# A change to a kernel

A Trainium2 kernel in raw Bass. Each change is traced through the code before it is run; then its result is given, and at the end why.

## The inputs

From the reference program:

~~~python
kernel_name = 'mk_flamingo_gated_d1_seqx_r4_2958f5'
~~~

The reference program's inputs, by name, type and shape:

~~~text
x: float32 [16, 256, 256]
ctx_1024: float32 [16, 256, 256]
g_xattn: float32 [1]
g_ffn: float32 [1]
L0_xattn_igate_w: float32 [8, 768]
L0_xattn_igate_b: float32 [8]
L0_xattn_fgate_w: float32 [8, 768]
L0_xattn_fgate_b: float32 [8]
L0_xattn_ln_scale: float32 [256]
L0_ffn_gate_w: float32 [256, 8]
L0_ffn_ew1: float32 [8, 256, 512]
L0_ffn_ew2: float32 [8, 256, 512]
L0_ffn_ew3: float32 [8, 512, 256]
L0_ffn_sw1: float32 [256, 512]
L0_ffn_sw2: float32 [256, 512]
L0_ffn_sw3: float32 [512, 256]
~~~

## The kernel

This version passes the check below. Parts that the changes do not touch are left out, as marked.

~~~python
import math
from contextlib import ExitStack
import concourse.bass as bass
from concourse import mybir
F32 = mybir.dt.float32
F16 = mybir.dt.float16
BF16 = mybir.dt.bfloat16
I32 = mybir.dt.int32
U32 = mybir.dt.uint32
ALU = mybir.AluOpType
ACT = mybir.ActivationFunctionType
AX = mybir.AxisListType
P = 128
# ... lines 14 to 20 left out
def wait_from(eng, sem, value):
    if isinstance(value, int) and value <= 0:
        return
    eng.wait_ge(sem, value)
# ... lines 25 to 37 left out
def looped(eng, unroll, first, end, step):
    with eng.Fori(0, (end - first) // unroll) as i:
        for u in range(unroll):
            step(unroll * i + (first + u), (first + u) % unroll, i + (first + u) // unroll)
def within(b, lag, batches):
    return not isinstance(b, int) or 0 <= b - lag < batches
def flamingo_block(nc, x, ctx_in, g_xattn, g_ffn, igate_w, igate_b, fgate_w, fgate_b, ln_scale,
                   gate_w, ew1, ew2, ew3, sw1, sw2, sw3, out):
    B, S, D = x.shape
    NH = igate_w.shape[0]
    DH = D // NH
    VW = DH + 1
    E = gate_w.shape[1]
    HID = ew1.shape[2]
    TPB = S // P
    TT = B * TPB
# ... lines 54 to 57 left out
    assert BH == P and DH == 32 and HID == 4 * P and TPB == 2
    QK_SCALE = DH ** -0.5
    HSIDE = TPB * (NH // 2) * (DH + 1)
    KH = HID // P
    PIECE = C * HID
    PIECES = 3 * (E + 1)
    TOP = 2
    NT = (TOP * TT * P + E * (P - 1)) // P
# ... lines 66 to 71 stand in the diff
            return stack.enter_context(nc.sbuf_tensor(name, shape, dt))
        def sem(name):
            return es.enter_context(nc.semaphore(name))
        x_v = x.rearrange("b (t p) d -> p (b t) d", p=P)
        c_v = ctx_in.rearrange("b (t p) d -> p (b t) d", p=P)
        out_v = out[0:TT * P, :].rearrange("(t p) d -> p t d", p=P)
        qk = nc.dram_tensor("qk_split", [B, 2, 2, NH, DH, S], F16, kind="Internal").ap()
        slots = nc.dram_tensor("slots", [FILL * (B - 2) * P, ROW // 2], U32, kind="Internal").ap()
        slots_h = slots.bitcast(F16)
        slots_k = slots.rearrange("(k p) w -> p k w", p=P)
        am = nc.dram_tensor("gate_parts", [3, 2, BH, S], BF16, kind="Internal").ap()
        ident = sb("ident", [P, P], F32)
        ident_h = sb("ident_h", [P, P], F16)
# ... lines 85 to 90 left out
        xr = xr_w[:].bitcast(F16)
        rg = sb("rg", [P, C, E], F32)
        rg16 = sb("rg16", [P, 2, C, E], F16)
        half = sb("half", [P, TT], F32)
# ... lines 95 to 103 left out
        early = ExitStack()
        with early:
            shared_pieces = sb("shared_pieces", [P, 3, 2, PIECE], F16, early)
# ... lines 107 to 112 left out
            ks = sb("ks", [P, 2, NH, S], F16, early)
            qs = sb("qs", [P, 2, NH, S], F16, early)
            a_rows = sb("a_rows", [P, 2, NH, S], BF16, early)
            m_rows = sb("m_rows", [P, 2, NH, S], BF16, early)
            loading = ExitStack()
            with loading:
# ... lines 119 to 122 left out
                gw = sb("gw", [P, 2, 2, C, 2 * NH], F16, loading)
                gw_tmp = sb("gw_tmp", [P, C, 2 * NH], F32, loading)
                split = sb("split", [P, 4, 2, 2, C, S], F16, loading)
                g_tok = sb("g_tok", [P, TPB, 2, BH], F32, loading)
                am32 = sb("am32", [P, 2, S], F32, loading)
                am_r = sb("am_r", [P, 2, S], F32, loading)
                am_p = sb("am_p", [P, 3, 2, S], BF16, loading)
            ones, zf, zt, lf, cs, nd, en_h = (xr_w[:, k, 0:S].bitcast(F32) for k in range(7))
# ... lines 131 to 143 left out
        w16 = sb("w16", [P, PIECES, 2, PIECE], F16)
        xt = sb("xt", [P, 4, 2 * C, P], F16)
        slot_xt = sb("slot_xt", [P, 4, 2 * C, P], F16)
        slot_i = sb("slot_i", [P, TOP, TT], U32)
        tile_e = sb("tile_e", [P, NT], I32)
# ... lines 149 to 186 stand in the diff
        hid_x = [turning[:, 2 + k].rearrange("p (c s) -> p c s", s=P) for k in range(2)]
        meta = xr_w[:, :, D:ROW // 2].bitcast(F32)
        gates_ps = ps[:, 4, :].rearrange("p (t g n) -> p t g n", t=TPB, g=2)
# ... lines 190 to 202 left out
        dve_step, x_stats_done, division, residual_added = (
            sem(n) for n in ("dve_step", "x_stats_done", "division", "residual_added"))
        heads_in = [sem(f"heads_in{u}") for u in range(2)]
        arg_ready, s_ready, decay_ready, c_ready, h_ready, h_read = (
            sem(n) for n in ("arg_ready", "s_ready", "decay_ready", "c_ready", "h_ready", "h_read"))
# ... lines 208 to 214 left out
        row_normal, row_hi, row_lo = sem("row_normal"), sem("row_hi"), sem("row_lo")
# ... lines 216 to 226 left out
        piece_hi, piece_lo = sem("piece_hi"), sem("piece_lo")
        up1, up2, silu, hid_ready, hid_hi, hid_lo, down_done = (
            sem(n) for n in ("up1", "up2", "silu", "hid_ready", "hid_hi", "hid_lo", "down_done"))
        y_ready, y_out = sem("y_ready"), sem("y_out")
# ... lines 231 to 233 left out
        def _(sp):
# ... lines 235 to 264 left out
            def load_piece(src, slot):
                sp.dma_start(stage[:, slot], src).then_inc(stage_in[slot], 16)
            def expert_piece(e, m):
                w, chunks = ((ew1, C), (ew2, C), (ew3, KH))[m]
                return w[at(e)].rearrange("e (c p) n -> p (e c) n", c=chunks)
            sw_pieces = [w.rearrange("(c p) n -> p c n", p=P) for w in (sw1, sw2, sw3)]
            for k in range(2):
                load_piece(sw_pieces[k], k)
# ... lines 273 to 277 left out
            def turn_rows(b, u):
                sp.wait_ge(row_lo, b + 1)
                if not isinstance(b, int) or b > 1:
                    sp.wait_ge(logits_done, TPB * (b - 1))
                sp.sem_inc(turn_order, 1)
                for t in range(TPB):
                    sp.dma_start_transpose(slot_xt[:, 2 * u + t],
                                           xr[:, at(TPB * b + t), 0:2 * D].rearrange("p o d -> p (o d)")
                                           ).then_inc(row_turned[2 * u + t], 16)
            def turn_pair(m, q, last_use=None):
                if not isinstance(m, int) or m > 1:
                    sp.wait_ge(up2, 2 * m - 2)
                    sp.sem_inc(turn_order, 1)
                for t in range(TPB):
                    sp.dma_start_transpose(xt[:, 2 * q + t],
                                           xr[:, at(TPB * m + t), 0:2 * D].rearrange("p o d -> p (o d)")
                                           ).then_inc(xt_in[2 * q + t], 16)
# ... lines 295 to 300 stand in the diff
                    load_piece(sw_pieces[2], 0)
                if 2 < b < 5:
                    sp.wait_ge(piece_lo, b - 1)
                    load_piece(expert_piece(0, b - 3), b % 2)
# ... lines 305 to 311 stand in the diff
            for b in range(B - 2, B):
# ... lines 313 to 332 stand in the diff
                wait_from(sp, up2, TT + k - 3)
                sp.sem_inc(turn_order, 1)
                sp.dma_start_transpose(slot_xt[:, u], slots_h[at(P * k, P), 0:2 * D]).then_inc(slot_xt_in[u], 16)
            def turn_hid(k, u):
                sp.wait_ge(hid_lo, TT + k + 1)
                sp.sem_inc(turn_order, 1)
                if not isinstance(k, int) or k > 1:
                    sp.wait_ge(down_done, TT + k - 1)
                sp.sem_inc(turn_order, 1)
# ... lines 342 to 348 stand in the diff
            for k in range(4):
                turn_and_load(k, k, 0)
            looped(sp, 4, 4, NT - 7, turn_and_load)
            for k in range(NT - 7, NT - 4):
                turn_and_load(k, k % 4, k // 4)
            for k in range(NT - 4, NT):
                turn_hid(k, k)
            for p in range(2):
                sp.wait_ge(added[p], 16 * ((NT + 1 - p) // 2))
        @block.gpsimd
        def _(pool):
            order = Steps(pool, pool_step)
            order.then(nc.gpsimd.memset(ident[:], 0.0))
            order.then(nc.gpsimd.affine_select(out=ident[:], in_=ident[:], compare_op=ALU.not_equal, fill=1.0,
# ... lines 363 to 365 left out
            order.then(nc.gpsimd.affine_select(out=causal[:], in_=causal[:], compare_op=ALU.is_ge, fill=MASKED,
# ... lines 367 to 370 left out
            order.then(nc.gpsimd.affine_select(out=earlier[:], in_=earlier[:], compare_op=ALU.is_ge, fill=0.0,
# ... lines 372 to 374 left out
            nc.gpsimd.iota(pad_row[:, D + E:D + E + 1].bitcast(I32), pattern=[[0, 1]], base=TT * P,
                           channel_multiplier=1).then_inc(pad_set, 1)
            order.then(nc.gpsimd.memset(meta, 0.0))
            nc.gpsimd.iota(xr_w[:, :, D + E:D + E + 1].bitcast(I32), pattern=[[P, TT], [0, 1]], base=0,
                           channel_multiplier=1).then_inc(meta_set, 1)
            nc.gpsimd.memset(eps[:], LN_EPS)
            nc.gpsimd.memset(half[:], -0.5).then_inc(half_set, 1)
# ... lines 382 to 390 left out
            def reciprocal_root(n, tiles):
                pool.wait_ge(var_ready, n)
                nc.gpsimd.tensor_tensor(rstd[:, tiles], small[:, 6, tiles], half[:, tiles], ALU.pow).then_inc(rstd_ready, 1)
# ... lines 394 to 397 left out
            def scale(b, slot):
# ... lines 399 to 402 left out
                nc.gpsimd.tensor_tensor(h_scale[:, slot], h_scale[:, slot], half[:, 0:TPB], ALU.pow).then_inc(h_std, 1)
                pool.wait_ge(h_std, b + 1)
                nc.gpsimd.tensor_tensor(h_shift[:, slot], h_shift[:, slot], h_scale[:, slot], ALU.mult).then_inc(h_rstd, 1)
            def residual(b, slot):
# ... lines 407 to 411 left out
                nc.gpsimd.tensor_tensor(x_n, x_n, h_n, ALU.add).then_inc(residual_added, 1)
            def x1_factors(b, slot):
# ... lines 414 to 418 left out
                nc.gpsimd.tensor_tensor(x1_scale[:, slot], x1_scale[:, slot], half[:, 0:TPB], ALU.pow).then_inc(x1_std, 1)
                pool.wait_ge(x1_std, b + 1)
                nc.gpsimd.tensor_tensor(x1_shift[:, slot], x1_shift[:, slot], x1_scale[:, slot], ALU.mult).then_inc(x1_rstd, 1)
            def row_low(b, slot):
                pool.wait_ge(row_hi, b + 1)
                rows = xr[:, at(TPB * b, TPB)]
                nc.gpsimd.tensor_tensor(rows[:, :, D:2 * D], xn[:, slot], rows[:, :, 0:D], ALU.subtract).then_inc(row_lo, 1)
# ... lines 426 to 436 left out
            looped(pool, 2, 4, B, finish)
            for b in range(B, B + 4):
                finish(b, b % 2, 0)
# ... lines 440 to 445 stand in the diff
            order.then(nc.gpsimd.iota(pairs_i[:], pattern=[[16, (NT + 1) // 2], [0, 2]], base=-16, channel_multiplier=0))
            order.then(nc.gpsimd.tensor_copy(pairs_f[:], pairs_i[:]))
            nc.gpsimd.memset(ones_t[:], 1.0).then_inc(numbers, 1)
# ... lines 449 to 452 left out
            for k in range(TOP):
# ... lines 454 to 459 left out
            def add_rows(k, u, i):
                pool.wait_ge(ye_ready, k + 1)
                if not isinstance(k, int) or k > 2:
                    earlier_adds = pool.value_load(adds_before[0:1, at(k)], min_val=16, max_val=16 * NT)
# ... lines 464 to 473 left out
            looped(pool, 4, 4, NT - 3, add_rows)
            for k in range(NT - 3, NT):
                add_rows(k, k % 4, k // 4)
        @block.scalar
        def _(act):
# ... lines 479 to 491 left out
            def high(b, u, i):
# ... lines 493 to 496 left out
                nc.scalar.activation(split[:, u % 4, 0, 0], ps[:, p], ACT.Copy).then_inc(hi_ready, 1)
                act.wait_ge(k_tr, b + 1)
                nc.scalar.activation(split[:, u % 4, 1, 0], ps[:, 2 + p], ACT.Copy).then_inc(hi_ready, 1)
                act.wait_ge(c_in[u], 16 * i + 16)
                nc.scalar.activation(v_ext[:, at(TPB * b, TPB), :, 0:DH],
                                     c_raw[:, u].rearrange("p t (h d) -> p t h d", h=NH), ACT.Copy).then_inc(v_ready, 1)
                if not isinstance(b, int) or b > 0:
# ... lines 504 to 522 left out
            def normal_rows(b, slot):
                act.wait_ge(x1_rstd, b + 1)
                wait_from(act, row_lo, b - 1)
                for t in range(TPB):
                    last = nc.scalar.activation(xn[:, slot, t], xs[:, at(TPB * b + t)].rearrange("p o d -> p (o d)"),
                                                ACT.Identity, bias=x1_shift[:, slot, t:t + 1],
                                                scale=x1_scale[:, slot, t:t + 1])
                last.then_inc(row_normal, 1)
                act.wait_ge(row_normal, b + 1)
                nc.scalar.activation(xr[:, at(TPB * b, TPB), 0:D], xn[:, slot], ACT.Copy).then_inc(row_hi, 1)
            def piece_high(k, slot, turn):
                act.wait_ge(stage_in[slot], 16 * turn + 16)
                piece = shared_pieces[:, k, 0] if isinstance(k, int) and k < 3 else w16[:, at(k), 0].rearrange(
                    "p o n -> p (o n)")
                nc.scalar.activation(piece, stage[:, slot], ACT.Copy, scale=W_SCALE).then_inc(piece_hi, 1)
            def decays_and_normal(b, u, i):
                for pair in range(NH // 2):
                    decays(NH // 2 * b + pair, pair % 2)
                    if pair == 1 and within(b, 4, B):
                        normal_rows(b - 4, u)
                    if pair == 2 and within(b, 2, B):
                        normal_heads(b - 2, u)
                if isinstance(b, int) and 1 <= b < 4:
                    piece_high(b - 1, (b - 1) % 2, (b - 1) // 2)
            for b in range(6):
                decays_and_normal(b, b % 2, 0)
            looped(act, 2, 6, B, decays_and_normal)
            def gate_silu(n, p):
# ... lines 551 to 560 stand in the diff
                e = act.value_load(tile_e[0:1, at(k)], min_val=0, max_val=E - 1)
                act.wait_ge(down_done, TT + k + 1)
                act.wait_ge(slot_meta_in[u], 16 * i + 16)
                if isinstance(k, int) and k == 0:
                    act.wait_ge(y_out, 16 * B)
                if not isinstance(k, int) or k > 1:
                    act.wait_ge(added[u % 2], 32 * i + 16 * (u // 2))
                nc.scalar.activation(y[:, u % 2], ps[:, 4 + u % 2, 0:D], ACT.Copy,
                                     scale=slot_meta[:, u, 0:E].bitcast(F32)[:, at(e)]).then_inc(ye_ready, 1)
                if ahead:
# ... lines 571 to 596 stand in the diff
                if not isinstance(k, int) or k > 1:
                    act.wait_ge(hid_turned[u % 2], 32 * i + 16 * (u // 2))
                nc.scalar.activation(hid_s[u % 2][:, 0:HID], hid[:], ACT.Copy).then_inc(hid_hi, 1)
            def expert_step(k, u, i):
                gate_silu(TT + k, u % 2)
                split_high(k, u, i)
                if not isinstance(k, int) or k > 1:
                    expert_y(k - 2, (u - 2) % 4, i if u > 1 else i - 1, True)
            act.wait_ge(piece_lo, PIECES)
            act.wait_ge(scattered, 16 * TOP * TT)
# ... lines 607 to 610 left out
            looped(act, 4, 4, NT - 3, expert_step)
            for k in range(NT - 3, NT):
                expert_step(k, k % 4, k // 4)
            for k in range(NT - 2, NT):
                expert_y(k, k % 4, k // 4, False)
        @block.vector
        def _(dve):
            order = Steps(dve, dve_step)
            def layer_stats(tiles):
# ... lines 620 to 622 left out
                nc.vector.tensor_tensor(s[:, 1], me, mo, ALU.subtract)
# ... lines 624 to 628 left out
            def gate_weights():
# ... lines 630 to 636 left out
                nc.vector.tensor_tensor(gw[:, :, 1], gw_sum[:], gw[:, :, 0], ALU.subtract).then_inc(gw_ready, 1)
# ... lines 638 to 642 left out
            for first, end in ((0, B // 2), (B // 2, B)):
                looped(dve, 4, first, end, x_stats)
# ... lines 645 to 648 left out
            def queries(b, u, i):
                p = u % 2
                wait_from(dve, q_tr, b - 1)
                for t in range(TPB):
                    n = TPB * b + t
                    last = nc.vector.tensor_scalar(qn[:, p, t], xs[:, at(n)].rearrange("p o d -> p (o d)"),
                                                   mean[:, at(n)], rstd[:, at(n)], ALU.subtract, ALU.mult)
                last.then_inc(qn_ready, 1)
            def low(b, u, i):
                p = u % 2
                for w in range(2):
                    dve.wait_ge(hi_ready, 2 * b + w + 1)
                    nc.vector.tensor_tensor(split[:, u, w, 1].rearrange("p c s -> p (c s)"), ps[:, 2 * w + p],
                                            split[:, u, w, 0].rearrange("p c s -> p (c s)"),
                                            ALU.subtract).then_inc(lo_ready, 1)
# ... lines 664 to 670 left out
            looped(dve, 4, 4, B - 4, queries_and_low)
# ... lines 672 to 684 left out
            ig, fg = ps[:, 5, 0:S], ps[:, 5, S:2 * S]
# ... lines 686 to 689 left out
            order.then(nc.vector.tensor_tensor(lf[:], zf[:], zt[:], ALU.subtract))
            order.then(nc.vector.tensor_tensor_scan(cs[:], ones[:], lf[:], 0.0, ALU.mult, ALU.add))
            order.then(nc.vector.tensor_tensor(am32[:, 1], ig, cs[:], ALU.subtract))
# ... lines 693 to 695 left out
            order.then(nc.vector.tensor_tensor(am_r[:], am32[:], am_p[:, 0], ALU.subtract))
            order.then(nc.vector.tensor_copy(am_p[:, 1], am_r[:]))
            order.then(nc.vector.tensor_tensor(am32[:], am_r[:], am_p[:, 1], ALU.subtract))
# ... lines 699 to 701 left out
            nc.vector.tensor_scalar(en[:].rearrange("p t n -> p (t n)"), ps[:, 6, 0:S], DEN_EPS, None,
# ... lines 703 to 708 left out
            def mix(n, pair, j):
                q = pair % 2
                if j == 0:
                    dve.wait_ge(decay_ready, n + 1)
                    wait_from(dve, h_ready, n - 3)
# ... lines 714 to 716 left out
            def divide(b, slot, side, part):
# ... lines 718 to 720 left out
                if part == 0:
                    dve.wait_ge(h_ready, 2 * (m + 1))
# ... lines 723 to 732 left out
                else:
# ... lines 734 to 736 left out
                    if not isinstance(b, int) or b > 1:
                        dve.wait_ge(residual_added, b - 1)
# ... lines 739 to 750 left out
            def residual_stats(b, slot, t):
                if t == 0:
                    dve.wait_ge(residual_added, b + 1)
                    wait_from(dve, x1_mv_ready, b - 1)
                done = nc.vector.bn_stats(x1_bn[:, slot, t], xs[:, at(TPB * b + t)].rearrange("p o d -> p (o d)"))
                if t == TPB - 1:
                    done.then_inc(x1_stats, 1)
# ... lines 758 to 761 left out
            def piece_low(k, slot):
                dve.wait_ge(piece_hi, k + 1)
                w = shared_pieces[:, k] if isinstance(k, int) and k < 3 else w16[:, at(k)].rearrange("p o g n -> p (o g) n")
                nc.vector.scalar_tensor_tensor(w[:, 1], stage[:, slot], W_SCALE, w[:, 0], ALU.mult,
                                               ALU.subtract).then_inc(piece_lo, 1)
            def mix_and_finish(b, u, i):
                for k in range(NH):
                    if k == 1 and within(b, 2, B):
                        dve.wait_ge(h_read, 2 * (b - 1))
                    if k == 2 and within(b, 2, B):
                        dve.wait_ge(h_stats, b - 1)
                    if k == 7 and within(b, 3, B):
                        dve.wait_ge(x1_stats, b - 2)
                        wait_from(dve, x1_rstd, b - 4)
                    if within(b, 0, B):
                        mix(NH // 2 * b + k // 2, k // 2, k % 2)
                    if within(b, 1, B):
                        divide(b - 1, 1 - u, k // 4, k % 4)
                    if within(b, 2, B):
                        if k == 1:
                            head_stats(b - 2, u)
                        if k == 2:
                            head_mean_var(b - 2, u)
                    if within(b, 3, B):
                        if k == 3:
                            residual_stats(b - 3, 1 - u, 0)
                        if k == 5:
                            residual_stats(b - 3, 1 - u, 1)
                        if k == 7:
# ... lines 791 to 800 stand in the diff
            by_expert = lambda a: a.unsqueeze(1).broadcast_to([P, TT, E])
            def pick(k, values, best):
                order.then(nc.vector.tensor_reduce(top[:, best], values[:], AX.X, ALU.max))
                order.then(nc.vector.tensor_tensor(tmp[:], values[:], by_tile(top[:, best]), ALU.is_equal))
                order.then(nc.vector.tensor_tensor(tmp[:], tmp[:], by_expert(rev[:]), ALU.mult))
                order.then(nc.vector.tensor_reduce(top[:, 2], tmp[:], AX.X, ALU.max))
                order.then(nc.vector.tensor_tensor(hot[:, k], tmp[:], by_tile(top[:, 2]), ALU.is_equal))
            def read_logits():
                dve.wait_ge(logits_done, TT)
                dve.wait_ge(numbers, 1)
                lg_t = lg[:].rearrange("p (b t) e -> p b t e", t=TPB)
# ... lines 812 to 816 left out
            def first_choice():
                read_logits()
                pick(0, lg, 0)
                order.then(nc.vector.scalar_tensor_tensor(lg[:], hot[:, 0], -3e38, lg[:], ALU.mult, ALU.add))
            def second_choice():
                pick(1, lg, 1)
                nc.vector.tensor_tensor(hot_b[:], hot[:, 0], hot[:, 1], ALU.add).then_inc(hot_ready, 1)
                nc.vector.tensor_tensor(top[:, 3], top[:, 1], top[:, 0], ALU.subtract).then_inc(gap_ready, 1)
            def softmax_weights():
                dve.wait_ge(gap_exp, 1)
                order.then(nc.vector.tensor_scalar(top[:, 5], top[:, 4], 1.0, None, ALU.add))
                order.then(nc.vector.reciprocal(top[:, 6], top[:, 5]))
                order.then(nc.vector.tensor_scalar(top[:, 6], top[:, 6], gains[:, 1:2], None, ALU.mult))
                order.then(nc.vector.tensor_tensor(top[:, 7], top[:, 4], top[:, 6], ALU.mult))
            def expert_weights():
                order.then(nc.vector.tensor_tensor(tmp[:], hot[:, 0], by_tile(top[:, 6]), ALU.mult))
                order.then(nc.vector.tensor_tensor(pos[:], hot[:, 1], by_tile(top[:, 7]), ALU.mult))
                dve.wait_ge(meta_set, 1)
                nc.vector.tensor_tensor(meta[:, :, 0:E], tmp[:], pos[:], ALU.add).then_inc(meta_set, 1)
            def routing_ranks():
# ... lines 837 to 839 left out
                for e in range(E):
                    last = nc.vector.tensor_tensor_scan(cum[:, :, e], ones_t[:], totals[:, :, e], 0.0, ALU.mult, ALU.add)
                order.then(last)
                order.then(nc.vector.tensor_tensor(pos[:], cum[:], totals, ALU.subtract))
                order.then(nc.vector.tensor_tensor(pos[:], pos[:], before, ALU.add))
            def expert_starts():
                order.then(nc.vector.tensor_tensor(fill[:], cum[:, TT - 1, :].unsqueeze(2).broadcast_to([P, E, TT]),
                                                   thresh[:].unsqueeze(1).broadcast_to([P, E, TT]), ALU.is_gt))
                order.then(nc.vector.tensor_reduce(per_e[:, 0], fill[:], AX.X, ALU.add))
                order.then(nc.vector.tensor_tensor_scan(per_e[:, 1], ones_t[:, 0:E], per_e[:, 0], 0.0, ALU.mult, ALU.add))
                order.then(nc.vector.tensor_tensor(per_e[:, 2], per_e[:, 1], per_e[:, 0], ALU.subtract))
                order.then(nc.vector.tensor_scalar(per_e[:, 3], per_e[:, 2], float(P), None, ALU.mult))
                order.then(nc.vector.tensor_tensor(pos[:], pos[:], by_expert(per_e[:, 3]), ALU.add))
            def pick_slot(k):
                order.then(nc.vector.tensor_tensor(tmp[:], pos[:], hot[:, k], ALU.mult))
                order.then(nc.vector.tensor_reduce(slot_f[:, k], tmp[:], AX.X, ALU.add))
            def both_slots():
                pick_slot(0)
                pick_slot(1)
                nc.vector.tensor_copy(slot_i[:], slot_f[:]).then_inc(routed, 1)
            def routing_tiles():
                order.then(nc.vector.tensor_tensor(past[:], count_f[:].unsqueeze(2).broadcast_to([P, NT, E]),
                                                   per_e[:, 1].unsqueeze(1).broadcast_to([P, NT, E]), ALU.is_ge))
                order.then(nc.vector.tensor_reduce(tile_f[:], past[:], AX.X, ALU.add))
                order.then(nc.vector.tensor_scalar(tile_f[:], tile_f[:], float(E - 1), None, ALU.min))
                nc.vector.tensor_copy(tile_e[:], tile_f[:]).then_inc(routed, 1)
                order.then(nc.vector.tensor_tensor(past[:], past[:], per_e[:, 0].unsqueeze(1).broadcast_to([P, NT, E]),
                                                   ALU.mult))
                order.then(nc.vector.tensor_reduce(first_f[:, 0], past[:], AX.X, ALU.add))
                nc.vector.tensor_tensor(first_f[:, 1], first_f[:, 0], count_f[:], ALU.is_equal)
                order.then(nc.vector.tensor_scalar(first_f[:, 2], count_f[:], per_e[:, 1, E - 1:E], None, ALU.is_ge))
                order.then(nc.vector.tensor_tensor(first_f[:, 0], first_f[:, 1], first_f[:, 2], ALU.max))
                nc.vector.scalar_tensor_tensor(adds_before[:], first_f[:, 0], 16.0, pairs_f[:, 1:NT + 1], ALU.mult,
                                               ALU.add).then_inc(routed, 1)
            def hid_product(n, p):
                dve.wait_ge(silu, n + 1)
# ... lines 876 to 919 stand in the diff
                nc.vector.tensor_tensor(hid_s[u % 2][:, HID:2 * HID], hid[:], hid_s[u % 2][:, 0:HID],
                                        ALU.subtract).then_inc(hid_lo, 1)
# ... lines 922 to 929 stand in the diff
            for k in range(NT - 3, NT):
                expert_step(k, k % 4, k // 4)
        @block.tensor
        def _(pe):
# ... lines 934 to 949 left out
            def turn(b, u, i):
                p = u % 2
                wait_from(pe, lo_ready, 2 * b - 2)
                for done, src, bank in ((q_tr, qn[:, p], p), (k_tr, c_raw[:, u], 2 + p)):
# ... lines 954 to 957 left out
                    for t in range(TPB):
                        for c in range(C):
                            last = nc.tensor.transpose(ps[:, bank, S * c + P * t:S * c + P * (t + 1)],
                                                       src[:, t, P * c:P * (c + 1)], ident[:])
                    last.then_inc(done, 1)
                if not isinstance(b, int) or b > 0:
# ... lines 964 to 967 left out
            for g in range(2):
                for t in range(TPB):
                    last = nc.tensor.transpose(ps[:, 5, S * g + P * t:S * g + P * (t + 1)], g_tok[:, t, g, :], ident[:])
# ... lines 971 to 981 left out
            def exponents(b, u, turn, pair):
# ... lines 983 to 986 left out
                for j in range(2):
                    h = 2 * pair + j
                    bank = ps[:, 2 * q + j]
                    nc.tensor.matmul(bank[:, 0:S], a_rows[:, u, h, 0:P], m_rows[:, u, h, :], start=True, stop=False,
                                     skip_group_check=True)
                    nc.tensor.matmul(bank[:, S:S + P], a_rows[:, u, h, P:S], m_rows[:, u, h, P:S], start=False,
# ... lines 993 to 997 left out
            def scores(b, u, pair):
                n = NH // 2 * b + pair
                for j in range(2):
                    h = 2 * pair + j
                    wait_from(pe, c_ready, 2 * n - 1 + j)
                    nc.tensor.matmul(ps[:, 4 + j, 0:S], ks[:, u, h, 0:P], qs[:, u, h, :], start=True, stop=True)
                    nc.tensor.matmul(ps[:, 4 + j, S:S + P], ks[:, u, h, P:S], qs[:, u, h, P:S], start=True,
                                     stop=True).then_inc(s_ready, 1)
            def heads(b, pair, logits_of=None):
# ... lines 1007 to 1021 left out
                last.then_inc(h_ready, 1)
            def logits(b, slot, turn, t):
                pe.wait_ge(row_turned[2 * slot + t], 16 * turn + 16)
                if isinstance(b, int) and b == 0:
                    pe.wait_ge(rg_ready, 1)
                terms = [(c, a, g) for c in range(C) for a, g in SPLIT]
                for k, (c, a, g) in enumerate(terms):
                    last = nc.tensor.matmul(ps[:, 6 + t, at(LOGITS + E * b, E)], slot_xt[:, 2 * slot + t, C * a + c],
# ... lines 1030 to 1036 stand in the diff
                        exponents(*ahead)
                    if pair >= 2 or not first:
                        heads(b if pair >= 2 else b - 1, (pair - 2) % (NH // 2), done)
                    if ahead:
# ... lines 1041 to 1047 left out
                for u in range(2):
                    attend(2 * i + u, u, i)
            attend(B - 2, 0, B // 2 - 1)
            attend(B - 1, 1, B // 2 - 1, last=True)
# ... lines 1052 to 1058 stand in the diff
            def ranks():
                pe.wait_ge(hot_ready, 1)
                nc.tensor.matmul(ps[:, 4, 0:TT * E], earlier[:], hot_b[:].rearrange("p t e -> p (t e)"), start=True,
                                 stop=True)
                nc.tensor.matmul(ps[:, 4, TT * E:2 * TT * E], ones_b[:], hot_b[:].rearrange("p t e -> p (t e)"), start=True,
                                 stop=True).then_inc(ranks_done, 1)
            def up_pair(n, p, q, w):
                wait_from(pe, hid_ready, n - 1)
                for m, done in ((0, up1), (1, up2)):
                    for jj in range(2):
                        j = 2 * p + jj
                        terms = [(c, a, g) for c in range(C) for a, g in ((0, 0), (1, 0), (0, 1))]
                        for k, (c, a, g) in enumerate(terms):
                            last = nc.tensor.matmul(ps[:, 2 * m + p, S * jj:S * (jj + 1)],
                                                    w[m][:, g, HID * c + P * j:HID * c + P * (j + 1)],
                                                    xt[:, 2 * q:2 * q + 2, C * a + c],
                                                    start=k == 0, stop=k == len(terms) - 1)
                    last.then_inc(done, 1)
            def down_pair(n, p, w):
                pe.wait_ge(hid_lo, n + 1)
                terms = [(jj, a, g) for jj in range(2) for a, g in SPLIT]
                for t in range(TPB):
# ... lines 1081 to 1087 stand in the diff
            def up(n, p, piece, x_t):
                wait_from(pe, hid_ready, n - 1)
                for m, done in ((0, up1), (1, up2)):
                    terms = [(c, a, g) for c in range(C) for a, g in SPLIT]
                    for k, (c, a, g) in enumerate(terms):
                        w = w16[:, at(piece + m), g, HID * c:HID * (c + 1)].rearrange("p o n -> p (o n)")
                        last = nc.tensor.matmul(ps[:, 2 * m + p], x_t[:, D * a + P * c:D * a + P * (c + 1)], w,
                                                start=k == 0, stop=k == len(terms) - 1)
                    last.then_inc(done, 1)
            def down(n, piece, h_t, bank=5):
                terms = [(c, a, g) for c in range(KH) for a, g in SPLIT]
                for k, (c, a, g) in enumerate(terms):
                    w = w16[:, at(piece + 2), g, D * c:D * (c + 1)].rearrange("p o n -> p (o n)")
                    last = nc.tensor.matmul(ps[:, bank, 0:D], h_t[:, HID * a + P * c:HID * a + P * (c + 1)], w,
                                            start=k == 0, stop=k == len(terms) - 1)
                last.then_inc(down_done, 1)
# ... lines 1104 to 1110 left out
            sw = [shared_pieces[:, k] for k in range(3)]
            def shared_step(n, u, i):
                m, p, q = 2 * i + u // 2, u % 2, u // 2
                if p == 0:
# ... lines 1115 to 1135 stand in the diff
                pe.reg_load(expert_of[u], tile_e[0:1, at(k)])
            def pieces_of(u):
                return 3 + 3 * pe.snap(expert_of[u], min_val=0, max_val=E - 1)
            def expert_step(k, u, i):
# ... lines 1140 to 1147 stand in the diff
                    down_expert(k - 2, (u - 2) % 4, i if u > 1 else i - 1, pieces_of((u - 2) % 4))
            pe.wait_ge(routed, 2)
            load_expert(0, 0)
            pe.wait_ge(piece_lo, PIECES)
            for k in range(4):
                expert_step(k, k, 0)
            looped(pe, 4, 4, NT - 3, expert_step)
            for k in range(NT - 3, NT):
                expert_step(k, k % 4, k // 4)
            for k in range(NT - 2, NT):
# ... lines 1158 to 1161 left out
def kernel(**inputs):
# ... lines 1163 to 1168 left out
    for name in _INS:
        a = _np.ascontiguousarray(inputs[name])
        arrays[f"in_{name}_dram"] = a
        args.append(nc.dram_tensor(f"in_{name}_dram", a.shape, _mybir.dt.from_np(a.dtype), kind="ExternalInput").ap())
    b, s, d = inputs['x'].shape
# ... lines 1174 to 1177 left out
~~~

## The check

Each version is built for the chip and then run in the instruction-level simulator with its race detector on. The run must end, and the outputs must be finite and agree with the reference within bounds. A version can fail by a data race, a semaphore race, a deadlock, NaN or inf, wrong values, a read of memory that it has not written, or a refusal by the build. The simulator fills memory that was never written with NaN and refuses most reads of bytes that still belong to an earlier tile.

## Change 1, to the kernel above

~~~diff
--- before.py
+++ after.py
@@ -66,6 +66,8 @@
     FILL = -(-NT // (B - 2))
     ROW = 2 * D + 32
     LOGITS = 272
+    LAG = 5
+    FIRST = 6
     es = ExitStack()
     with es:
         def sb(name, shape, dt, stack=es):
@@ -149,38 +151,36 @@
         adds_before = sb("adds_before", [P, NT], I32)
         act_g = sb("act_g", [P, HID], F32)
         hid = sb("hid", [P, HID], F32)
-        hid_t = sb("hid_t", [P, 2, HID], F16)
+        hid_t = sb("hid_t", [P, 2, 2, HID], F16)
         y = sb("y", [P, 2, D], F32)
-        routing = ExitStack()
-        with routing:
-            lg = sb("lg", [P, TT, E], F32, routing)
-            hot = sb("hot", [P, TOP, TT, E], BF16, routing)
-            hot_b = sb("hot_b", [P, TT, E], BF16, routing)
-            pos = sb("pos", [P, TT, E], F32, routing)
-            spare = w16[:, PIECES - 3:PIECES].rearrange("p k g n -> p (k g n)").bitcast(F32)
-            room = [0]
-            def scratch(shape):
-                size = math.prod(shape)
-                flat = spare[:, room[0]:room[0] + size]
-                room[0] += size
-                return flat if len(shape) == 1 else flat.rearrange(
-                    "p (a b) -> p a b" , b=shape[1])
-            cum = scratch([TT, E])
-            top = scratch([8, TT])
-            slot_f = scratch([TOP, TT])
-            per_e = scratch([4, E])
-            past = scratch([NT * E // 2]).bitcast(BF16).rearrange("p (n e) -> p n e", e=E)
-            tile_f = scratch([NT])
-            count_i = scratch([NT]).bitcast(I32)
-            count_f = scratch([NT])
-            pairs_i = scratch([NT + 1]).bitcast(I32)
-            pairs_f = scratch([NT + 1])
-            first_f = scratch([3, NT])
-            rev = scratch([E])
-            thresh = scratch([TT])
-            ones_t = scratch([TT])
-            tmp = scratch([TT * E]).rearrange("p (t e) -> p t e", e=E)
-            fill = lg[:].rearrange("p t e -> p (t e)").rearrange("p (e t) -> p e t", e=E)
+        spare = w16[:, PIECES - 3:PIECES].rearrange("p k g n -> p (k g n)").bitcast(F32)
+        room = [0]
+        def scratch(shape):
+            size = math.prod(shape)
+            flat = spare[:, room[0]:room[0] + size]
+            room[0] += size
+            return flat if len(shape) == 1 else flat.rearrange(
+                "p (a b) -> p a b" , b=shape[1])
+        cum = scratch([TT, E])
+        lg = scratch([TT, E])
+        pos = scratch([TT, E])
+        hot = scratch([TOP * TT * E // 2]).bitcast(BF16).rearrange("p (k t e) -> p k t e", k=TOP, e=E)
+        hot_b = scratch([TT * E // 2]).bitcast(BF16).rearrange("p (t e) -> p t e", e=E)
+        top = scratch([8, TT])
+        slot_f = scratch([TOP, TT])
+        per_e = scratch([4, E])
+        past = scratch([NT * E // 2]).bitcast(BF16).rearrange("p (n e) -> p n e", e=E)
+        tile_f = scratch([NT])
+        count_i = scratch([NT]).bitcast(I32)
+        count_f = scratch([NT])
+        pairs_i = scratch([NT + 1]).bitcast(I32)
+        pairs_f = scratch([NT + 1])
+        first_f = scratch([3, NT])
+        rev = scratch([E])
+        thresh = scratch([TT])
+        ones_t = scratch([TT])
+        tmp = scratch([TT * E]).rearrange("p (t e) -> p t e", e=E)
+        fill = lg[:].rearrange("p t e -> p (t e)").rearrange("p (e t) -> p e t", e=E)
         slot_meta = sb("slot_meta", [P, 4, ROW // 2 - D], U32)
         turning = stage[:].rearrange("p k n -> p (k n)").bitcast(F16).rearrange("p (k n) -> p k n", k=4)
         hid_s = [turning[:, k] for k in range(2)]
@@ -295,6 +295,8 @@
             sp.wait_ge(pad_set, 1)
             for b in range(2, 6):
                 load_heads(b, b % 2, b // 2)
+                if b == 5:
+                    turn_rows(0, 0)
                 fill_slots(b)
                 if b == 2:
                     sp.wait_ge(piece_lo, 1)
@@ -305,7 +307,7 @@
             def load_and_turn(b, u, i):
                 load_heads(b, u, i)
                 fill_slots(b)
-                turn_rows(b - 6, u)
+                turn_rows(b - LAG, (u - LAG) % 2)
             for b in range(6, 8):
                 load_and_turn(b, b % 2, b // 2)
             looped(sp, 2, 8, B - 2, load_and_turn)
@@ -313,20 +315,24 @@
                 load_and_turn(b, b % 2, b // 2)
             for m in range(2):
                 turn_pair(m, m)
-            for b in range(B - 6, B):
+            for b in range(B - LAG, B - 2):
                 turn_rows(b, b % 2)
+            turn_pair(2, 0)
+            turn_rows(B - 2, 0)
+            turn_pair(3, 1)
+            turn_rows(B - 1, 1)
             def store_shared(m):
                 sp.wait_ge(y_ready, m + 1)
                 sp.dma_start(out_v[:, at(TPB * m, TPB)], y[:]).then_inc(y_out, 16)
-            def next_piece(n):
-                if n < PIECES - 4:
-                    sp.wait_ge(piece_lo, n + 3)
-                    load_piece(expert_piece((n + 1) // 3, (n + 1) % 3), n % 2)
-            for n in range(1, TT - 1):
+            def next_piece(k):
+                sp.wait_ge(piece_lo, k - 1)
+                load_piece(expert_piece((k - 3) // 3, (k - 3) % 3), k % 2)
+            for n in range(4, TT):
                 if n % 2 == 0:
-                    store_shared(n // 2 - 1)
-                next_piece(n)
-                if n % 2 == 1 and n // 2 + 2 < B:
+                    store_shared(n // 2 - 2)
+                if 6 <= n <= PIECES:
+                    next_piece(n - 1)
+                if n % 2 == 1 and 3 < n // 2 + 2 < B:
                     turn_pair(n // 2 + 2, n // 2 % 2)
             sp.wait_ge(scattered, 16 * TOP * TT)
             def load_rows(k, u, i):
@@ -342,7 +348,8 @@
                 sp.dma_start_transpose(hid_x[u % 2], hid_s[u % 2]).then_inc(hid_turned[u % 2], 16)
             for k in range(4):
                 load_rows(k, k, 0)
-            store_shared(B - 1)
+            for m in range(B - 2, B):
+                store_shared(m)
             def turn_and_load(k, u, i):
                 turn_hid(k, u)
                 load_rows(k + 4, u, i + 1)
@@ -440,6 +447,7 @@
             def number(dst, columns, pattern, base):
                 order.then(nc.gpsimd.iota(count_i[:, 0:columns], pattern=pattern, base=base, channel_multiplier=0))
                 order.then(nc.gpsimd.tensor_copy(dst, count_i[:, 0:columns]))
+            pool.wait_ge(row_lo, B)
             number(rev[:], E, [[-1, E]], E)
             number(thresh[:], TT, [[P, TT]], 0)
             number(count_f[:], NT, [[1, NT]], 0)
@@ -551,10 +559,10 @@
                 act.wait_ge(up1, n + 1)
                 wait_from(act, hid_ready, n)
                 nc.scalar.activation(act_g[:], ps[:, p], ACT.Silu, scale=1.0 / W_SCALE).then_inc(silu, 1)
-            def hid_high(n):
+            def hid_high(n, p):
                 act.wait_ge(hid_ready, n + 1)
-                wait_from(act, down_done, n)
-                nc.scalar.activation(hid_t[:, 0], hid[:], ACT.Copy).then_inc(hid_hi, 1)
+                wait_from(act, down_done, n - 1)
+                nc.scalar.activation(hid_t[:, p, 0], hid[:], ACT.Copy).then_inc(hid_hi, 1)
             def load_meta(k, u):
                 act.dma_start(slot_meta[:, u], slots[at(P * k, P), D:ROW // 2]).then_inc(slot_meta_in[u], 16)
             def expert_y(k, u, i, ahead=True):
@@ -571,26 +579,25 @@
                     load_meta(k + 2, (u + 2) % 4)
             def shared_step(n, p, i):
                 gate_silu(n, p)
-                hid_high(n)
-                if not isinstance(n, int) or 1 <= n < PIECES - 2:
-                    piece_high(n + 2, p, i + 1)
+                hid_high(n, p)
+                if not isinstance(n, int) or FIRST <= n < PIECES + 3:
+                    piece_high(n - 3, 1 - p, i - 2 + p)
             normal_rows(B - 4, 0)
             normal_heads(B - 2, 0)
+            normal_rows(B - 3, 1)
             act.wait_ge(h_ready, NH // 2 * B)
             shared_step(0, 0, 0)
             normal_heads(B - 1, 1)
-            normal_rows(B - 3, 1)
+            normal_rows(B - 2, 0)
+            shared_step(1, 1, 0)
+            normal_rows(B - 1, 1)
             act.wait_ge(residual_added, B)
-            shared_step(1, 1, 0)
-            normal_rows(B - 2, 0)
-            shared_step(2, 0, 1)
-            normal_rows(B - 1, 1)
-            for n in range(3, 7):
+            for n in range(2, 7):
                 shared_step(n, n % 2, n // 2)
             act.wait_ge(gap_ready, 1)
             nc.scalar.activation(top[:, 4], top[:, 3], ACT.Exp, scale=1.0 / W_SCALE).then_inc(gap_exp, 1)
-            looped(act, 2, 7, PIECES - 2, shared_step)
-            for n in range(PIECES - 2, TT):
+            looped(act, 2, 7, PIECES + 2, shared_step)
+            for n in range(PIECES + 2, TT):
                 shared_step(n, n % 2, n // 2)
             def split_high(k, u, i):
                 act.wait_ge(hid_ready, TT + k + 1)
@@ -791,10 +798,11 @@
                             residual_mean_var(b - 3, 1 - u)
                 if isinstance(b, int) and 1 <= b < 4:
                     piece_low(b - 1, (b - 1) % 2)
+            mix_and_finish(0, 0, 0)
             dve.wait_ge(rg_in, 16 * C)
             order.then(nc.vector.tensor_scalar(rg16[:, 0], rg[:], W_SCALE, None, ALU.mult))
             nc.vector.scalar_tensor_tensor(rg16[:, 1], rg[:], W_SCALE, rg16[:, 0], ALU.mult, ALU.subtract).then_inc(rg_ready, 1)
-            for b in range(4):
+            for b in range(1, 4):
                 mix_and_finish(b, b % 2, b // 2)
             looped(dve, 2, 4, B, mix_and_finish)
             by_tile = lambda a: a.unsqueeze(2).broadcast_to([P, TT, E])
@@ -876,44 +884,41 @@
                 dve.wait_ge(up2, n + 1)
                 wait_from(dve, hid_lo, n)
                 nc.vector.tensor_tensor(hid[:], act_g[:], ps[:, 2 + p], ALU.mult).then_inc(hid_ready, 1)
-            def hid_low(n):
+            def hid_low(n, p):
                 dve.wait_ge(hid_hi, n + 1)
-                nc.vector.tensor_tensor(hid_t[:, 1], hid[:], hid_t[:, 0], ALU.subtract).then_inc(hid_lo, 1)
+                nc.vector.tensor_tensor(hid_t[:, p, 1], hid[:], hid_t[:, p, 0], ALU.subtract).then_inc(hid_lo, 1)
             def shared_y(m):
                 dve.wait_ge(down_done, TPB * m + TPB)
                 wait_from(dve, y_out, 16 * m)
                 nc.vector.scalar_tensor_tensor(y[:], ps[:, 5].rearrange("p (t d) -> p t d", t=TPB), gains[:, 1:2],
                                                xs[:, at(TPB * m, TPB)], ALU.mult, ALU.add).then_inc(y_ready, 1)
             def shared_step(n, p, half, between=None):
+                if p == 0 and (not isinstance(n, int) or n >= 4):
+                    shared_y(half - 2)
                 hid_product(n, p)
-                if p == 0 and (not isinstance(n, int) or n > 0):
-                    shared_y(half - 1)
-                hid_low(n)
-                if not isinstance(n, int) or 1 <= n < PIECES - 2:
-                    if isinstance(n, int) and n == 1:
-                        dve.wait_ge(residual_added, B)
-                        dve.wait_ge(h_ready, NH // 2 * B)
-                    piece_low(n + 2, p)
+                hid_low(n, p)
+                if not isinstance(n, int) or FIRST <= n < PIECES + 3:
+                    piece_low(n - 3, 1 - p)
                 if between:
                     between()
             mix_and_finish(B, 0, 0)
+            mix_and_finish(B + 1, 1, 0)
             shared_step(0, 0, 0)
-            mix_and_finish(B + 1, 1, 0)
             shared_step(1, 1, 0)
             mix_and_finish(B + 2, 0, 0)
             shared_step(2, 0, 1)
             shared_step(3, 1, 1)
-            shared_step(4, 0, 2, first_choice)
-            shared_step(5, 1, 2, second_choice)
-            shared_step(6, 0, 3, routing_ranks)
-            shared_step(7, 1, 3, expert_starts)
-            shared_step(8, 0, 4, both_slots)
-            shared_step(9, 1, 4, softmax_weights)
-            shared_step(10, 0, 5, expert_weights)
-            shared_step(11, 1, 5, routing_tiles)
-            shared_step(12, 0, 6)
-            looped(dve, 2, 13, PIECES - 2, shared_step)
-            for n in range(PIECES - 2, TT):
+            shared_step(4, 0, 2)
+            shared_step(5, 1, 2, first_choice)
+            shared_step(6, 0, 3, second_choice)
+            shared_step(7, 1, 3, routing_ranks)
+            shared_step(8, 0, 4, expert_starts)
+            shared_step(9, 1, 4, both_slots)
+            shared_step(10, 0, 5, softmax_weights)
+            shared_step(11, 1, 5, expert_weights)
+            shared_step(12, 0, 6, routing_tiles)
+            looped(dve, 2, 13, PIECES + 2, shared_step)
+            for n in range(PIECES + 2, TT):
                 shared_step(n, n % 2, n // 2)
             def split_low(k, u):
                 dve.wait_ge(hid_hi, TT + k + 1)
@@ -922,8 +927,8 @@
             def expert_step(k, u, i):
                 hid_product(TT + k, u % 2)
                 split_low(k, u)
-                if isinstance(k, int) and k == 0:
-                    shared_y(B - 1)
+                if isinstance(k, int) and k < 3 and k % 2 == 0:
+                    shared_y(B - 2 + k // 2)
             for k in range(4):
                 expert_step(k, k, 0)
             looped(dve, 4, 4, NT - 3, expert_step)
@@ -1030,7 +1035,7 @@
                                             rg16[:, g, c, :], start=k == 0, stop=k == len(terms) - 1)
                 last.then_inc(logits_done, 1)
             def attend(b, u, i, first=False, last=False):
-                done = (b - 6, u, i - 3) if not isinstance(b, int) or b > 5 else None
+                done = (b - LAG, 1 - u, i - 3 + u) if not isinstance(b, int) or b >= LAG else None
                 for pair in range(NH // 2):
                     ahead = (b, u, i, pair + 1) if pair < NH // 2 - 1 else None if last else (b + 1, 1 - u, i + u, 0)
                     if ahead:
@@ -1052,7 +1057,7 @@
             for pair in (2, 3):
                 heads(B - 1, pair)
             def late_logits(b):
-                if b == B - 6:
+                if b == B - LAG:
                     pe.wait_ge(h_read, 2 * B)
                 for t in range(TPB):
                     logits(b, b % 2, b // 2, t)
@@ -1081,7 +1086,7 @@
                     for k, (jj, a, g) in enumerate(terms):
                         j = 2 * p + jj
                         last = nc.tensor.matmul(ps[:, 5, D * t:D * (t + 1)],
-                                                hid_t[:, a, S * jj + P * t:S * jj + P * (t + 1)],
+                                                hid_t[:, p, a, S * jj + P * t:S * jj + P * (t + 1)],
                                                 w[2][:, g, D * j:D * (j + 1)], start=p == 0 and t == 0 and k == 0,
                                                 stop=p == 1 and k == len(terms) - 1, skip_group_check=True)
                 last.then_inc(down_done, 1)
@@ -1115,21 +1120,24 @@
                     for t in range(TPB):
                         pe.wait_ge(xt_in[2 * q + t], 16 * i + 16)
                 up_pair(n, p, q, sw)
-                if not isinstance(n, int) or n > 0:
-                    if p == 1:
-                        wait_from(pe, y_ready, m)
-                    down_pair(n - 1, 1 - p, sw)
+                if not isinstance(n, int) or n > 1:
+                    if p == 0:
+                        wait_from(pe, y_ready, m - 1)
+                    down_pair(n - 2, p, sw)
             pe.wait_ge(piece_lo, 3)
-            for n in range(4):
-                shared_step(n, n, 0)
-                if n < 3:
-                    late_logits(B - 6 + n)
-            for n in range(4, 8):
-                if n < 7:
-                    late_logits(B - 7 + n)
+            late_logits(B - 5)
+            shared_step(0, 0, 0)
+            late_logits(B - 4)
+            shared_step(1, 1, 0)
+            late_logits(B - 3)
+            shared_step(2, 2, 0)
+            late_logits(B - 2)
+            shared_step(3, 3, 0)
+            shared_step(4, 0, 1)
+            late_logits(B - 1)
+            for n in range(5, 8):
                 shared_step(n, n % 4, 1)
-                if n == 6:
-                    ranks()
+            ranks()
             looped(pe, 4, 8, TT, shared_step)
             expert_of = [pe.alloc_register(f"expert_of{u}") for u in range(4)]
             def load_expert(k, u):
@@ -1140,8 +1148,10 @@
                 up_expert(k, u, i, pieces_of(u))
                 if not isinstance(k, int) or k < NT - 1:
                     load_expert(k + 1, (u + 1) % 4)
-                if isinstance(k, int) and k == 0:
-                    down_pair(TT - 1, 1, sw)
+                if isinstance(k, int) and k < 2:
+                    if k == 0:
+                        pe.wait_ge(y_ready, B - 1)
+                    down_pair(TT - 2 + k, k, sw)
                 elif not isinstance(k, int) or k > 1:
                     if isinstance(k, int) and k == 3:
                         pe.wait_ge(y_ready, B)
~~~

### Trace

1. Hunks in order.
- LAG = 5, FIRST = 6 are new constants.
- `hid_t` becomes [P, 2, 2, HID] F16 (2 KiB more). `lg`, `hot`, `hot_b` and `pos` leave their own SBUF for `spare`, the last three slots of `w16`.
- sp: `turn_rows(0, 0)` at b == 5; `turn_rows(b - LAG, (u - LAG) % 2)`; the tail interleaves `turn_pair(2, 0)` and `turn_pair(3, 1)`; `next_piece` and `store_shared` move later; two stores follow `load_rows`.
- pool: `pool.wait_ge(row_lo, B)` before the number tables.
- act: `hid_high` with parity and `down_done` lag; `piece_high(n - 3, 1 - p, i - 2 + p)`; `normal_rows` reordered; loop bounds PIECES + 2.
- dve: `mix_and_finish(0)` before `rg16`; `hid_low` parity; `shared_y(half - 2)` first; `piece_low(n - 3, 1 - p)`; routing steps one later.
- pe: `done` with LAG; `down_pair(n - 2, p)`; `late_logits` order; `ranks` after step 7; the tail downs at k = 0, 1.

2. Sizes. P = 128, DH = 32, BH = 128, TPB = 2, S = 256, C·S = 512 from `ps[:, p]`, so C = 2, D = 256, NH = 8, B = 16, TT = 32. HID = 512, PIECE = 1024. `meta` holds E columns plus an index in 16 words, and LOGITS + E·B ≤ 512 gives E ≤ 15; E = 8 is likely, PIECES = 27. Spare is 3·2·1024 F16 = 3072 fp32. Scratch with E = 8, NT = (8192 + 1016)//128 = 71: cum, lg, pos 768; hot 256; hot_b 128; top 256; slot_f 64; per_e 32; past 284; tile_f, count_i, count_f 213; pairs 144; first_f 213; rev 8; thresh, ones_t 64; tmp 256. The sum is 2686, inside 3072. `scratch` returns 2D only for two-dimensional shapes; `hot` is flat and rearranged to four dims. `lg[:]`, `hot[:, k]` work on views. 8 is even, so the halves are exact. SBUF growth is 2 KiB against removal of about 4.6 KiB.

3. When is spare overwritten by real pieces? Slots PIECES−3..PIECES−1 = 24..26 are written by `piece_high(n - 3)` at n = 27, 28, 29 on act and `piece_low` on dve. Step routing ends at dve n = 12. Pool users: `number` tables before, and `scattered` work uses `slot_i`, `meta`, and not scratch as far as printed. `adds_before` is separate. PE reads `hot_b` in `ranks` after step 7; dve's `routing_ranks` (its lines partly omitted) uses `ranks_done`. The `Exp` on act reads top after n = 6. All precede n = 27: act's n = 27 waits `hid_ready` 28, which dve increments after step 12, so reads are done. First writes to spare: w16 memory at addresses allocated after the `early` stack closes. Does w16 overlay early buffers? The `with early` closes before w16, so w16 aliases `shared_pieces`, ks, qs or others; the exact overlap depends on omitted allocations. w16 is 27·4 KiB = 108 KiB; shared_pieces is 12 KiB, at the start, thus aliases w16 slots 0..2. Indeed k<3 pieces live in shared_pieces, and PIECES slots include 0..2. Yet only slots 3.. get used by experts (`3 + 3 * ...`), so 0..2 alias shared_pieces deliberately.

4. Do spare slots alias live early buffers? Slots 24..26 lie at 96–108 KiB from the start. Early contents: shared 12; omitted lines; ks 8, qs 8, a_rows 8, m_rows 8; loading with split 32 KiB, g_tok 4, am32 2, and so on. Old code already wrote `number` tables to spare; now `pool.wait_ge(row_lo, B)` is added, which pool itself increments in its last `row_low`. That implies they come after attention, so pool order is fixed. What ties lg's writes? dve `first_choice` at n = 5, following `h_ready` waits. `divide` for B − 1 waits `h_ready` 2·(m+1) up to its end, so attention matmuls are finished. Old `piece_low` waited `residual_added` B and `h_ready` NH//2·B; both are gone on dve. Yet act and dve expert pieces begin at n = 6.

5. Does act keep its guards? `act.wait_ge(h_ready, NH // 2 * B)` precedes shared_step 0, and `act.wait_ge(residual_added, B)` precedes step 2. dve's `piece_low(3)` waits `piece_hi` 4, incremented by act after those waits; so dve is ordered transitively.

6. Act order: is `act.wait_ge(residual_added, B)` placed after `normal_rows(B - 1, 1)` consistent? `normal_rows(B − 1)` waits `x1_rstd` B, which needs `residual_mean_var(B − 1)`, in dve `mix_and_finish(B + 2)` (b − 3). dve runs that after shared_step 1, so needs act's `silu` 1 and 2 and `hid_hi` 2: act's steps 0 and 1 precede. `normal_rows(B − 2)`, placed after act step 0 and `normal_heads(B − 1)`, needs x1_rstd B − 1, from `mix_and_finish(B + 1)`, which dve now runs before step 0. Does `mix_and_finish(B + 1)` need something act issues later? It does `divide` not (b − 1 = B out), `head_stats(B − 1)` at k = 1 waiting `h_read` 2(B) (by dve's divide lines or omitted), `h_stats` B; and residual stats of B − 2, waiting `residual_added` B − 1, which pool makes from `normal_heads(B − 2)` by act: before step 0. At k = 7, waits `x1_stats` B − 1 and `x1_rstd` B − 3, pool. Good. `normal_rows(B − 3)` before step 0 needs x1_rstd B − 2 from `mix_and_finish(B)` (residual B − 3): issued earlier, needing heads B − 3. `wait_from(act, row_lo, b - 1)` for B − 3 needs row_lo B − 4, pool after row_hi B − 4: earlier. Good. `normal_heads(B − 1)` needs h_rstd B, pool `scale(B − 1)`; `finish` order on pool omitted but steps lag is unchanged; pool `finish(B + 3)` order unchanged.

7. Pool's order: finish(b) probably holds scale(b − 2?), residual, x1_factors, row_low by lag. If x1_factors(B − 3) shared a finish with something following row_low or residual(B − 1), an old order existed: act order was rows(B−4), heads(B−2), step0, heads(B−1), rows(B−3), ... The new order differs only by moving rows(B − 3) before heads(B − 1). Pool's x1_factors(B − 3) might sit behind residual(B − 1), which waits for heads(B − 1), after step 0 on act. In the steady loop, act does normal_rows(b − 4) then normal_heads(b − 2) in iteration b; at b = B + 1 that is rows(B − 3) then heads(B − 1). So the new order is the steady pattern's own, which pool must already serve.

8. PE: step 0 requires xt pair 0. sp issues `turn_pair(0)`, `turn_pair(1)`, before `turn_rows(B−5..B−3)`; then `turn_pair(2, 0)`: `wait up2 ≥ 2m − 2 = 2`. PE order: late_logits(B − 5), step 0, logits(B − 4), step 1, logits(B − 3), step 2, .... up2 = 2 after step 1, PE step 1 needs logits(B − 4): turned before in sp. Good. turn_rows(B − 5): waits row_lo B − 4 and logits_done 2(B − 6): in-loop logits cover up to b − 5 = B − 6 at b = B − 1, i.e. logits_done = 2(B − 5). Good. turn_rows(B − 4): logits_done 2(B − 5), row_lo B − 3; fine. turn_rows(B − 3) slot 1: needs logits_done 2(B − 4) = after late_logits(B − 5), and row_lo B − 2, from rows(B − 3), on act before step 0. late_logits(B − 3) follows step 1 on PE. Does anything before it need it? no. turn_pair(2): up2 2, made. turn_rows(B − 2): row_lo B − 1, rows(B − 2) on act after step 0: fine; logits_done 2(B − 3) done on PE after step 0. PE logits(B − 2) after step 2. turn_pair(3, 1): up2 ≥ 4 needs PE step 3, after logits(B − 2). PE steps 2, 3 use pair 1; step 2's up waits hid_ready 1, step 3's hid_ready 2; dve supplies. Step 4 uses pair 2, then logits(B − 1): turn_rows(B − 1) is behind turn_pair(3), fine. Step 3's `down_pair(1, 1)` waits hid_lo 2.

9. xt overwriting: pair m goes to q = m % 2, last used by pair m − 2, whose steps are 2m − 4, 2m − 3; up2 ≥ 2m − 2 covers n = 2m − 3. Good. In the loop, turn_pair(n // 2 + 2) for odd n with n//2 + 2 > 3: n = 5 gives 4. The last, n // 2 + 2 < 16, n = 27 gives 15. Pair data xr row m: who guarantees row_lo B? turn_rows waited, sp order. Good. Does slot_xt's turned data complete? PE waits `row_turned`.

10. row_turned turn counts: logits(b − 5, 1 − u, i − 3 + u): b = 6 (u 0, i 3): block 1, slot 1, turn 0: correct. b = 5 (u 1, i 2): block 0, slot 0, turn 0. b = 7: block 2, slot 0, turn 1: correct. attend is called from a loop whose unprinted head may be int peels; with `not isinstance` b the loop must begin at ≥ 5; old required ≥ 6, so fine. sp: `turn_rows(b − 5, (u − 5) % 2)` = 1 − u. b = 6 → block 1, slot 1. `not isinstance(b) or b > 1`: b = 2 waits logits_done 2: logits(0) occurs at attend(5). Good.

11. Is a one-batch-tighter lag deadlocked? sp at b: turn_rows(b − 5) waits row_lo b − 4 and blocks load_heads(b + 1). rows(b − 5) happen in act iteration b − 1, which needs x1 factors from dve iteration b − 2; heads loaded are b. Needs PE attend up to b − 1 finished-ish, whose heads are loaded and whose `done` is logits(b − 6). exponents ahead at end of attend(b − 1) needs block b: loaded already. dve iteration b − 2 residual (b − 5); act iteration b − 1: `pair == 1` rows(b − 5), needing decays of b − 1. Pool row_low within its finish, whose lag is unprinted; pool's row_low might follow something in the same finish for a later block, but rows it serves are produced by act in the same iteration as heads(b − 3). Mid attend(b): logits(b − 5) needed after row_lo b − 4. Head loads for b + 1 need then finish before attend(b)'s last pair; turn lands first. Pool position: scale(b−3) before act heads; dve iteration b − 1 k = 2 gives it, fed by heads of block b − 3 and behind dve's wait for heads of block b − 2. All inside what is loaded. At b = 5: load_heads(5), then turn_rows(0): row_lo 1, act iteration 4, no dependence on load 6. `load_piece` after it at b = 5: `b < 5` so none. But fill_slots and the `stage` pieces: expert_piece(0, b − 3) at b = 3, 4 load pieces 3 and 4: slots 1, 0. Good.

12. Piece slots. Pieces 0,1,2 in slots 0,1,0; piece 3 slot 1 after piece_lo 2 (b=3), piece 4 slot 0 after piece_lo 3. Steps n ≥ 6 convert k = n − 3 = 3.. at slot 1 − p: n = 6, p 0, slot 1, turn i − 2 + p = 1: stage_in[1] ≥ 32 : pieces 1, 3. Good. n = 7: slot 0, turn 3 − 2 + 1 = 2: 48: pieces 0, 2, 4. n = 8: slot 1, turn 2: piece 5. In looped act with first 7, unroll 2: p = (7 + u) % 2, i = n // 2: correct. sp next_piece(n − 1): n = 6 loads piece 5 after piece_lo 4: slot 1. Correct; expert index (5 − 3)//3 = 0, m = 2. Last n = 27 gives piece 26. piece_high range to n = 29 → 26. act loop 7..28 even count 22; range(29, 32) handles 29 (< 30). Good. dve 13..28: 16. `piece_low` symbolic in loops: n − 3 ≥ 10.

13. sp blocking: n = 6 store_shared(1) waits y_ready 2, then piece_lo 4 (dve n = 6). shared_y(1) runs at dve n = 6 head. turn_pair(4) at n = 5: up2 ≥ 6, PE step 5. Store at n = 4: y_ready 1, from dve n = 4 after down_done 2. PE down_pair(1) is in step 3. Good. dve n = 6: shared_y(1) needs down_done 4: down_pair(3) in PE step 5, before step 6. PE step 5 up waits hid_ready 4. Fine. y rewriting waits y_out 16·m.

14. Bank 5 guard: down_pair(n − 2) p = 0 for pair m − 1 waits y_ready m − 1. n = 4: down_pair(2), waits y_ready 1: dve's n = 4 shared_y(0), before hid_product(4). PE did up of step 4 first; up waits hid_ready 3. No cycle. hid_t parity: hid_high(n) waits down_done n − 1, i.e. down(n − 2) done: act n = 4 needs down(2) in PE step 4, which needs dve shared_y(0). Good. hid itself: dve waits hid_lo n; act reads hid for hid_hi before hid_low.

15. `up(n)` banks: 2m + p, guarded hid_ready n − 1. Banks 0–3 at step 0: attention exponents finished; late_logits(B − 5) precedes with h_read 2B. h_read 2B precedes dve step 0 anyway. Banks 4 and 5 in step 2's down: scores consumed by c_ready, needed for heads done, h_ready. ps bank 4 for ranks: hot_ready by dve n = 6. PE: step 7 precedes `ranks`; its up waits hid_ready 6, n = 5's; its down_pair(5, 1) waits hid_lo 6. dve n = 7 `routing_ranks` waits ranks after its hid_low(7), which needs act step 7, PE step 7 done. No cycle. Logits: first_choice at n = 5 waits logits_done TT, PE logits(B − 1) after step 4: no dependence on dve n = 5's end. up of step 5 follows. Fine.

16. gap_ready on act after step 6: dve second_choice at n = 6 gives it; softmax at n = 10 waits gap_exp. Exp uses top in spare. `numbers` in read_logits: pool after row_lo B: pool's own finish, needs rows(B − 1) by act before step 2. Good. Bank 6/7 read hazards: logits banks 6, 7 read at n = 5 and PE writes elsewhere.

17. Tail. dve covers shared_y(half − 2) up to n = 30: m = 13. Expert k = 0: shared_y(14), k = 2: shared_y(15). PE: steps 30, 31 run down(28), down(29). k = 0: wait y_ready 15 = B − 1, down_pair(30, 0); here y_ready B − 1 means shared_y(14) has been read out, but shared_y(14) needs down_done 30 = down(29), done in step 31. dve k = 0 runs it after hid_product(32) and split_low(0), which need up_expert(0), issued first. Act expert_step(0): split_high(0) needs hid_turned only for k > 1. Good. shared_y(14) also waits y_out 224: stores 0..13: sp loop n = 4..31 stores even n → m 0..13. sp then does load_rows 0..3 before store 14: `wait_from(sp, up2, TT + k - 3)` for k = 3 needs up2 32; k = 0 needs 29. Hence no cycle. store 14 then 15. shared_y(15) at k = 2 waits y_out 240 and down_done 32: PE k = 1 down_pair(31, 1).

18. hid_t at dve tail fine. PE k = 1's down_pair(31) needs hid_lo 32: done. PE k = 2 goes to down_expert(0): bank 4 + u (expert_y reads `4 + u % 2`): bank 4 at k = 2, bank 5 at k = 3, guarded y_ready B. But sp `turn_hid(0)` sits after store_shared(15), which waits y_ready 16, from dve k = 2. dve k = 2 hid_product waits up2 35 and silu 35, split_low(2) waits hid_hi 35. Act's split_high(2): k > 1 waits `hid_turned[0]` ≥ 32·i + 16·(u // 2) = 16, which is turn_hid(0) on sp. So is there a cycle?

19. Trace it: act at k = 2 waits hid_turned[0] ≥ 16 before hid_hi 35. sp can issue turn_hid(0) only after `for m in range(B - 2, B): store_shared(m)`, whose m = 15 waits y_ready 16. y_ready 16 is dve's `shared_y(B - 2 + k // 2)` at k = 2, placed after `split_low(k, u)`, which opens `dve.wait_ge(hid_hi, TT + k + 1)` = 35. hid_hi 35 is act's k = 2 split. All three wait on each other. Does split_high(2) use that wait with i = 0, u = 2? 32·0 + 16·1 = 16, positive, printed as wait_ge. In the old code shared_y(15) came at k = 0, so no cycle existed. Is hid_turned[0] incremented elsewhere? Only `turn_hid` prints it, with k = 0 first inside `turn_and_load(0, 0, 0)`.

20. Weighing. Everything up to shared step 31 closes; the tail holds a three-engine cycle sp → dve → act → sp that depends on no schedule. Forecast: the run stops at expert step 2, act on hid_turned[0], dve on hid_hi, sp on y_ready. No earlier certain fault was found.

Verdict before the run: it deadlocks (chance of passing: 5 in 100).

### Result

The version deadlocked.

~~~text
DeadlockException: Deadlock detected!
simulate(): machine quiescent with 7 timeline(s) still parked — deadlock:
  Core 0: SP waits for DVE, DVE waits for ACT, ACT waits for SP.
  The program has branches, so an instruction said to be still to come may never run.
  Core 0: SP is stuck at I-635 (DMACopy, kernel.py:326): y_ready (Sem217) is 15 and must be >= 16. DVE I-3865 (TensorScalarPtr, kernel.py:893) would add 1, but comes 2 instructions after I-3862, where DVE is stuck.
  Core 0: DVE is stuck at I-3862 (TensorTensor, kernel.py:925): hid_hi (Sem214) is 34 and must be >= 35. ACT I-2015 (Activation, kernel.py:606) would add 1, but ACT is stuck at it; 8 more instructions would add to it.
  Core 0: ACT is stuck at I-2015 (Activation, kernel.py:606): hid_turned0 (Sem205) is 0 and must be >= 16. SP I-639 (DmaTransposeAnt, kernel.py:348) would add 16, but comes 3 instructions after I-635, where SP is stuck; 7 more instructions would add to it.
  Core 0: PE is stuck at I-8309 (FusedRegOps, just before kernel.py:1106): hid_turned0 (Sem205) is 0 and must be >= 16. SP I-639 (DmaTransposeAnt, kernel.py:348) would add 16, but comes 3 instructions after I-635, where SP is stuck; 7 more instructions would add to it.
  Core 0: PL is stuck at I-1252 (EventSemaphore, just before kernel.py:476): y_out (Sem218) is 240 and must be >= 256. SP I-635 (DMACopy, kernel.py:326) would add 16, but SP is stuck at it.
~~~

## Trying a fix

Step 19 of the trace found this cycle: SP at y_ready 15 of 16, DVE at hid_hi 34 of 35, ACT at hid_turned0 0 of 16. `shared_y(B - 1)` must come before `split_low(2)`; DVE step k = 1 follows the last `down_pair` without needing a turned expert tile.

~~~diff
--- before.py
+++ after.py
@@ -928,6 +928,6 @@
                 hid_product(TT + k, u % 2)
                 split_low(k, u)
-                if isinstance(k, int) and k < 3 and k % 2 == 0:
-                    shared_y(B - 2 + k // 2)
+                if isinstance(k, int) and k < 2:
+                    shared_y(B - 2 + k)
             for k in range(4):
                 expert_step(k, k, 0)
~~~

At k = 1, `shared_y(15)` needs down_done 32, from PE's `down_pair(31, 1)` in its own k = 1, and y_out 240, from store 14, which needs only y_ready 15. Neither needs hid_turned0, so store 15 and `turn_hid(0)` can follow. No buffer or count changes. The remaining risk is a race or wrong value in the expert tail that the deadlock hid; the traced handshakes make that unlikely. Chance of passing: 86 in 100.

The patched version passed the check.

The pass bears out the order traced through expert step 1, and no second fault showed; the patched version was not run on a chip. The patch cures the ring, keeps the two-step lag of `down_pair`, and gives up one expert step of delay for block 15. "must come before `split_low(2)`" holds only while SP stores block 15 before `turn_hid(0)`; moving that store would also do by the code, untested. "needs only y_ready 15" leaves out `load_rows`, whose `up2` waits precede store 14.

## Why change 1 failed

The deciding rule comes from the code: on in-order instruction streams, every remaining increment that a wait of the ring needs sits behind another wait of the ring. PE and PL are stuck downstream.

The old kernel also stored block 15 before `turn_hid`. It was protected by `shared_y(B - 1)` at k == 0, when neither split needs a turned tile. A chip would hang too, since no queue of the ring can reach the increment that another waits for; "Debugging Trainium Hangs" of the Trainium skill names an unsatisfiable set of semaphore waits as a usual cause.

The trace in hindsight. The forecast was right, by the right cause. Step 19 decided it, after step 18 raised the question.

False, though harmless:
- Step 2, "removal of about 4.6 KiB": with E = 8 the removed `lg`, `hot`, `hot_b` and `pos` are 1024 + 1024 + 512 + 1024 = 3584 bytes, 3.5 KiB.
- Step 4, "split 32 KiB, g_tok 4": `split` is 4·2·2·2·256·2 = 16384 bytes, 16 KiB; `g_tok` is 2·2·128·4 = 2048 bytes, 2 KiB.
- Step 7, "differs only by moving rows(B − 3)": that holds among rows and heads alone; against the shared steps, rows(B − 2) also moves ahead of step 1 and rows(B − 1) ahead of step 2.
- Step 15, "Banks 4 and 5 in step 2's down": `down_pair` writes only `ps[:, 5]`.

Step 3's overlay of `w16` on `shared_pieces`, step 4's aliasing and steps 7 and 11 on pool's `finish` order rest on left-out lines. The failing run reached `y_ready` 15, so no earlier deadlock exists there. The patched version passed with the rest of the change in place, so the check found no further fault in it, but that does not prove each guess.

To carry over. When a pipeline's last results are delayed into the next phase's first steps, follow each store's wait to its producer and check that neither the producer nor anything ahead of it on its engine needs, directly or through another engine, what the storing queue issues after that store.
